# A change to a kernel

A Trainium2 kernel in raw Bass for eight cores. Each change is traced through the code before it is run; then its result is given, and at the end why.

## The inputs

From the reference program:

~~~python
kernel_name = 'mk_sandwich_d1_jaxref_1024_7beb0c'
def setup_inputs(seed: int = 0):
    np.random.seed(seed)
    _w = jnp.asarray
    def _L0_attn_setup():
        import jax, jax.numpy as jnp
        import numpy as np
        NUM_HEADS = 16
        HEAD_DIM = 64
        DIM = NUM_HEADS * HEAD_DIM
        SCALE = HEAD_DIM ** (-0.25)
        key = jax.random.key(seed)
        ks = jax.random.split(key, 6)
        B, L = (2, 2048)
        s = DIM ** (-0.5)
        return {'x': jax.random.normal(ks[0], (B, L, DIM), dtype=jnp.float32), 'Wq': jax.random.normal(ks[1], (DIM, DIM), dtype=jnp.float32) * s, 'Wk': jax.random.normal(ks[2], (DIM, DIM), dtype=jnp.float32) * s, 'Wv': jax.random.normal(ks[3], (DIM, DIM), dtype=jnp.float32) * s, 'Wo': jax.random.normal(ks[4], (DIM, DIM), dtype=jnp.float32) * s, 'bo': jnp.zeros((DIM,), dtype=jnp.float32)}
    _L0_attn_in = _L0_attn_setup()
    def _L0_ffn_setup():
        import jax, jax.numpy as jnp
        import numpy as np
        D_IN, D_HID = (1024, 4096)
        def _ternary(key, shape):
            return jax.random.randint(key, shape, -1, 2).astype(jnp.float32)
        def _tlin(x, w, s):
            return jnp.einsum('bsi,oi->bso', x, w) * s
        key = jax.random.key(seed)
        ks = jax.random.split(key, 12)
        inv = lambda fan: 1.0 / np.sqrt(fan).astype(np.float32)
        return {'x': jax.random.normal(ks[0], (4, 2048, D_IN), dtype=jnp.float32), 'w1_w': _ternary(ks[1], (D_HID, D_IN)), 'w1_s': jax.random.uniform(ks[2], (D_HID,), dtype=jnp.float32) * inv(D_IN), 'w2_w': _ternary(ks[3], (D_HID, D_IN)), 'w2_s': jax.random.uniform(ks[4], (D_HID,), dtype=jnp.float32) * inv(D_IN), 'h1_w': _ternary(ks[5], (D_HID, D_HID)), 'h1_s': jax.random.uniform(ks[6], (D_HID,), dtype=jnp.float32) * inv(D_HID), 'h2_w': _ternary(ks[7], (D_HID, D_HID)), 'h2_s': jax.random.uniform(ks[8], (D_HID,), dtype=jnp.float32) * inv(D_HID), 'w3_w': _ternary(ks[9], (D_IN, D_HID)), 'w3_s': jax.random.uniform(ks[10], (D_IN,), dtype=jnp.float32) * inv(D_HID)}
    _L0_ffn_in = _L0_ffn_setup()
    _d = {
        "L0_attn_x": _L0_attn_in["x"],
        "L0_attn_Wq": _L0_attn_in["Wq"],
        "L0_attn_Wk": _L0_attn_in["Wk"],
        "L0_attn_Wv": _L0_attn_in["Wv"],
        "L0_attn_Wo": _L0_attn_in["Wo"],
        "L0_attn_bo": _L0_attn_in["bo"],
        "L0_ffn_w1_w": _L0_ffn_in["w1_w"],
        "L0_ffn_w1_s": _L0_ffn_in["w1_s"],
        "L0_ffn_w2_w": _L0_ffn_in["w2_w"],
        "L0_ffn_w2_s": _L0_ffn_in["w2_s"],
        "L0_ffn_h1_w": _L0_ffn_in["h1_w"],
        "L0_ffn_h1_s": _L0_ffn_in["h1_s"],
        "L0_ffn_h2_w": _L0_ffn_in["h2_w"],
        "L0_ffn_h2_s": _L0_ffn_in["h2_s"],
        "L0_ffn_w3_w": _L0_ffn_in["w3_w"],
        "L0_ffn_w3_s": _L0_ffn_in["w3_s"],
    }
    _x0 = _d["L0_attn_x"]
    _d["L0_attn_x"] = jax.random.normal(jax.random.fold_in(jax.random.key(seed), 1), (8, 4096, 1024), dtype=_x0.dtype)
    del _x0
    return _d
~~~

## The kernel

This version passes the check below. Parts that the changes do not touch are left out, as marked.

~~~python
import contextlib
import numpy as np
import concourse.bass as bass
import concourse.mybir as mybir
from concourse.bass_utils import run_bass_kernel_spmd
F32 = mybir.dt.float32
BF16 = mybir.dt.bfloat16
I32 = mybir.dt.int32
AF = mybir.ActivationFunctionType
ALU = mybir.AluOpType
EPS = 1e-5
T, D, HID, NHP = 4096, 1024, 4096, 8
DC = D // 128
HC = HID // 128
NU = T // 128
NB = T // 512
NP = NB * NHP
BPP = 16
NK = NP * BPP
NSLOT = 5
def make_order():
    base = []
    def group(key, n):
        base.append(("mm", key, n))
    def point(*what):
        base.append(("at",) + what)
    for u in range(4):
        base.append(("T", u))
    for g in range(NB):
        todo = [("K", 0, g)] + [("V", 0, 4 * g + i) for i in range(4)]
        if g == 0:
            todo.append(("Q", 0, 0))
        for i, key in enumerate(todo):
            group(key, DC)
            if g + 1 < NB and i < 4:
                base.append(("T", 4 * (g + 1) + i))
    late = [("Q", hp, g) for g in (2, 3, 4) for hp in range(NHP)]
    early = [("Q", hp, g) for g in (1, 5, 6, 7) for hp in range(NHP)]
    for key in [("K", 1, g) for g in range(6)]:
        group(key, DC)
    for hp in range(NHP):
        point("pair", hp)
        todo = []
        if hp < NHP - 1:
            todo += [("K", hp + 1, g) for g in range(0 if hp else 6, NB)] + [("Q", hp + 1, 0)]
        if hp < 3:
            todo += [("V", 1, c) for c in range(11 * hp, min(11 * hp + 11, NU))]
        else:
            n = 4 if hp < NHP - 1 else 16
            todo += early[4 * (hp - 3):4 * (hp - 3) + n]
        for key in todo:
            group(key, DC)
    for key in late[:8]:
        group(key, DC)
    late = late[8:]
    for b in range(NB + 1):
        def between(i):
            if b:
                group(("W", b - 1, i // 4, i % 4), HC)
            else:
                for key in late[2 * i:2 * i + 2]:
                    group(key, DC)
        if b < NB:
            point("z", b)
            for t in range(4):
                group(("Z", b, 0, t), NHP)
            for t in range(4):
                group(("Z", b, 1, t), NHP)
                if t:
                    point("res", b, t - 1)
            between(0)
            point("res", b, 3)
            point("ln2", b, 0)
            between(1)
            point("ln2", b, 1)
            group(("X", b, 0), 1)
            between(2)
            point("ln2", b, 2)
            group(("X", b, 1), 1)
            between(3)
            point("ln2", b, 3)
            group(("X", b, 2), 1)
            between(4)
            group(("X", b, 3), 1)
            between(5)
            between(6)
            between(7)
        else:
            for i in range(8):
                between(i)
            break
        if b:
            point("ln3", b - 1)
        for s in range(HC // 4 + 1):
            if s < HC // 4:
                for i in range(4):
                    group(("U", b, 4 * s + i), DC)
                    if b and s == 1:
                        point("fin", b - 1, i)
            if s:
                for i in range(4):
                    group(("G", b, 4 * s - 4 + i), DC)
        for s in range(2):
            for oc in range(HC):
                group(("H", b, s, oc), HC)
    point("ln3", NB - 1)
    for t in range(4):
        point("fin", NB - 1, t)
    z_at, pair_at, p = {}, [], 0
    for it in base:
        if it[0] == "mm":
            p += it[2]
        elif it[:2] == ("at", "z"):
            z_at[it[2]] = p
        elif it[:2] == ("at", "pair"):
            pair_at.append(p)
    fall = []
    lead, gap = 8, 10
    for b in range(NB):
        end = z_at[b] - lead * gap - 16
        if b == 0:
            to = pair_at[1:] + [end]
            for hp in range(NHP):
                fall += [pair_at[hp] + i * (to[hp] - pair_at[hp]) // BPP for i in range(BPP)]
        else:
            fall += [start + i * gap for i in range(lead)]
            first = start + lead * gap
            n = NHP * BPP - lead
            fall += [first + i * (end - first) // n for i in range(n)]
        start = end
    for i in range(lead):
        fall.append(start + i * gap)
    order, p, k = [], 0, 0
    due, after = [], []
    def bursts():
        nonlocal k
        while k < len(fall) and fall[k] <= p:
            order.append(("B", k))
            for a in after:
                if a[1] < 2:
                    order.append(("at", "recip", a[0], a[1]))
                else:
                    order.append(("at", "scale", a[0]))
                a[1] += 1
            after[:] = [a for a in after if a[1] < 3]
            if k >= BPP and k % BPP == 3:
                due.append(k // BPP - 1)
            k += 1
    for it in base:
        if it[0] != "mm":
            order.append(it)
            continue
        for i in due:
            order.append(("mm", ("N", i), 0, 1))
            after.append([i, 0])
        due.clear()
        lo = 0
        for j in range(it[2]):
            n = len(order)
            if k < len(fall) and fall[k] <= p:
                if j > lo:
                    order.append(("mm", it[1], lo, j))
                    lo = j
                bursts()
            p += 1
        order.append(("mm", it[1], lo, it[2]))
    assert k == len(fall) and not due and not after
    return order
GROUP_LEN = {"K": DC, "Q": DC, "V": DC, "Z": NHP, "X": 1, "N": 1, "U": DC, "G": DC,
             "H": HC, "W": HC}
def build_program():
    ORDER = make_order()
    FX, EVN, kq, KQ = {}, {}, 0, {}
    n_act = n_dve = 0
    for it in ORDER:
        if it[0] == "mm" and it[3] == GROUP_LEN[it[1][0]]:
            key = it[1]
            FX[key] = len(FX)
            if key[0] in "KQV":
                n_act += 1
                EVN[key] = n_act
                if key[0] in "KQ":
                    KQ[key] = kq
                    kq += 1
            else:
                n_dve += 1
                EVN[key] = n_dve
    BY_FX = {i: key for key, i in FX.items()}
    WB = {}
    for what in ([("wo", i) for i in range(2)]
                 + [(w, s) for s in range(HC // 4) for w in ("w1", "w2")]
                 + [(w, oc) for w in ("h1", "h2") for oc in range(HC)]
                 + [("w3", i) for i in range(8)]):
        WB[what] = len(WB)
    USES = {}
    SLABS = []
    def slab_of(key, j):
        kind = key[0]
        if kind == "Z":
            return key[1], "wo", key[2]
        if kind == "U":
            return key[1], "w1", key[2] // 4
        if kind == "G":
            return key[1], "w2", key[2] // 4
        if kind == "H":
            return key[1], ("h1", "h2")[key[2]], key[3]
        return key[1], "w3", key[2] * 4 + j // 8
    for it in ORDER:
        if it[0] == "mm" and it[1][0] in "ZUGHW":
            for j in range(it[2], it[3]):
                use = slab_of(it[1], j)
                if use not in USES:
                    USES[use] = len(SLABS)
                    SLABS.append(None)
                SLABS[USES[use]] = (use[1:], it[1], j)
    nc = bass.Bass("TRN2", target_bir_lowering=False)
    x_h = nc.dram_tensor("x", [T, D], F32, kind="ExternalInput").ap()
    wk_h = nc.dram_tensor("Wk", [128, NHP * D], F32, kind="ExternalInput").ap()
    wq_h = nc.dram_tensor("Wq", [128, NHP * D], F32, kind="ExternalInput").ap()
    wv_h = nc.dram_tensor("Wv", [2, 128, DC * 512], F32, kind="ExternalInput").ap()
    bo_h = nc.dram_tensor("bo", [D], F32, kind="ExternalInput").ap()
    w_h = {"wo": nc.dram_tensor("Wo", [2, 128, 4096], F32, kind="ExternalInput").ap()}
    for nm, n in (("w1", HC // 4), ("w2", HC // 4), ("h1", HC), ("h2", HC), ("w3", 8)):
        w_h[nm] = nc.dram_tensor(nm + "w", [n, 128, 4096], F32, kind="ExternalInput").ap()
    scl_h = {nm: nc.dram_tensor(nm + "s", [128, HC], F32, kind="ExternalInput").ap()
             for nm in ("w1", "w2", "h1", "h2")}
    w3s_h = nc.dram_tensor("w3s", [D], F32, kind="ExternalInput").ap()
    out_h = nc.dram_tensor("out", [T, D], F32, kind="ExternalOutput").ap()
    k_s = nc.dram_tensor("k_s", [NHP, 128, T], BF16, kind="Internal").ap()
    q_s = nc.dram_tensor("q_s", [NHP, 128, T], BF16, kind="Internal").ap()
    v_s = nc.dram_tensor("v_s", [NHP, 128, T], BF16, kind="Internal").ap()
    y_s = nc.dram_tensor("y_s", [T, D], F32, kind="Internal").ap()
    wb_s = nc.dram_tensor("wb_s", [len(WB), 128, 4096], BF16, kind="Internal").ap()
    with contextlib.ExitStack() as top:
        top.enter_context(nc.allow_low_precision(reason="bf16 matmul operand staging"))
        base = (nc.sbuf_base + 31) // 32 * 32
        top.enter_context(nc.sbuf_tensor("arena", [128, 207 * 512], BF16))
        def at(name, cols, dt, kb):
            return nc.alloc_sbuf_tensor_at(name, [128, cols], dt, offset=base + int(kb * 1024))
        def sem(name):
            return top.enter_context(nc.semaphore(name))
# ... lines 242 to 247 left out
        oS, rs = at("oS", 512, F32, 54), at("rs", 512, F32, 56)
        oT = at("oT", NHP * 512, BF16, 58)
        lnT = at("lnT", DC * 512, BF16, 66)
        HBa = at("HBa", HC * 512, BF16, 74)
        HBb = at("HBb", HC * 512, BF16, 106)
        ftm = at("ftm", 4 * D, F32, 106)
        zb = [at(f"zb{t}", D, F32, 122 + 4 * t) for t in range(4)]
        tmpg = [at(f"tmpg{i}", 2048, F32, 122 + 8 * i) for i in range(2)]
        slab = [at(f"slab{i}", 4096, BF16, 138 + 8 * i) for i in range(NSLOT)]
        stmp = [at(f"stmp{i}", 2048, BF16, 178 + 4 * i) for i in range(2)]
        htmp = [at(f"htmp{i}", 1024, F32, 178 + 4 * i) for i in range(2)]
        xy = [at(f"xy{i}", D, F32, 186 + 4 * i) for i in range(2)]
        bo_sb, s3b = at("bo_sb", D, F32, 194), at("s3b", D, F32, 198)
        lnT1 = [at(f"lnT1_{g}", DC * 512, BF16, 74 + 8 * g) for g in range(NB)]
        wk, wq = at("wk", NHP * D, BF16, 138), at("wq", NHP * D, BF16, 162)
        wv = at("wv", DC * 512, BF16, 154)
        xr = [xy[0], xy[1], at("xr2", D, F32, 24), at("xr3", D, F32, 28)]
        l2tm = [at("l2tm0", D, BF16, 178), at("l2tm1", D, BF16, 180)]
# ... lines 266 to 276 left out
        bst3 = at("bst3", 12, F32, 204 + 3 / 16)
        mv1 = at("mv1", 8, F32, 204 + 4 / 16)
        rs1 = at("rs1", 8, F32, 204 + 5 / 16)
        mvz = at("mvz", 8, F32, 204 + 6 / 16)
        rsz = at("rsz", 8, F32, 204 + 7 / 16)
        mv2 = at("mv2", 8, F32, 204 + 8 / 16)
        rs2 = at("rs2", 8, F32, 204 + 9 / 16)
        mv3 = at("mv3", 8, F32, 204 + 10 / 16)
        rs3 = at("rs3", 8, F32, 204 + 11 / 16)
        PS = top.enter_context(nc.psum_tensor("PS", [128, 8 * 512], F32))
        def bank(i):
            return PS[:, i * 512:(i + 1) * 512]
        def bank16(i):
            return bank(i).bitcast(BF16)
        def gbank(key):
            return 6 + FX[key] % 2
        iota_done, consts_done = sem("iota_done"), sem("consts_done")
        x_ld = [sem(f"x_ld{i}") for i in range(4)]
        s1_st, s1_v, s1_a, s1_r, ln1_n = (sem("s1_st"), sem("s1_v"), sem("s1_a"), sem("s1_r"),
                                          sem("ln1_n"))
        t1_tr, t1_ev = sem("t1_tr"), sem("t1_ev")
        wk_ld = [sem("wk_ld0"), sem("wk_ld")]
        wq_ld = [sem("wq_ld0"), sem("wq_ld")]
        wv_ld = sem("wv_ld")
        cast = [sem(f"cast{i}") for i in range(4)]
        slab_ld = [sem(f"slab_ld{i}") for i in range(NSLOT)]
        g_mm, a_ev, d_ev, w_free = sem("g_mm"), sem("a_ev"), sem("d_ev"), sem("w_free")
        kst_st = [sem(f"kst_st{i}") for i in range(4)]
        vst_st = [sem(f"vst_st{i}") for i in range(2)]
        kv_ld = [sem(f"kv_ld{i}") for i in range(2)]
        s_mm, p_exp, p_sum, o_done, os_ev = (sem("s_mm"), sem("p_exp"), sem("p_sum"),
                                             sem("o_done"), sem("os_ev"))
        os_c = sem("os_c")
        hi_ev, lo_s, lo_ev, rs_r, o_norm = (sem("hi_ev"), sem("lo_s"), sem("lo_ev"),
                                            sem("rs_r"), sem("o_norm"))
        xy_ld = [sem(f"xy_ld{i}") for i in range(2)]
        xy_use = sem("xy_use")
        c_ld = sem("c_ld")
        z_st, z_v, z_a, z_r, z_n = (sem("z_st"), sem("z_v"), sem("z_a"), sem("z_r"), sem("z_n"))
        l2_st, l2_v, l2_a, l2_r, l2_n = (sem("l2_st"), sem("l2_v"), sem("l2_a"), sem("l2_r"),
                                         sem("l2_n"))
        l3_st, l3_v, l3_a, l3_r, l3_n = (sem("l3_st"), sem("l3_v"), sem("l3_a"), sem("l3_r"),
                                         sem("l3_n"))
        y_st = [sem(f"y_st{t}") for t in range(4)]
        silu_ev, gelu_ev, out_st = sem("silu_ev"), sem("gelu_ev"), sem("out_st")
        def drained(key):
            return (a_ev if key[0] in "KQV" else d_ev), EVN[key]
        def done(key):
            return g_mm, FX[key] + 1
        def ends(it):
            return it[0] == "mm" and it[3] == GROUP_LEN[it[1][0]]
        def released(n):
            what, key, j = SLABS[n]
            if key[0] == "W" and j % 32 != 31:
                return w_free, key[1] * 6 + key[2] * 3 + j // 8 + 1
            return done(key)
        def x_use(b, t):
            return 8 * b - 4 + t if b else t
        def f_use(b, t):
            return (8 * b + 8 if b < NB - 1 else 8 * NB - 4) + t
        def sync_prog(e):
            for nm in ("w1", "w2", "h1", "h2"):
# ... lines 339 to 341 left out
            def load_pair(i):
                b, hp = divmod(i, NHP)
                if b == 0:
                    for r in range(2):
                        e.wait_ge(vst_st[r], 16 * 4 * (hp // 4 + 1))
                last = max(KQ["Q", hp, b], KQ["K", hp, NB - 1])
                for r in range(4):
                    e.wait_ge(kst_st[r], 16 * len(range(r, last + 1, 4)))
                if i >= 2:
                    e.wait_ge(o_done, i - 1)
                e.dma_start(kT[i % 2][:, :], k_s[hp]).then_inc(kv_ld[i % 2], 16)
                e.dma_start(qT[i % 2][:, :], q_s[hp][:, b * 512:(b + 1) * 512]) \
                    .then_inc(kv_ld[i % 2], 16)
                e.dma_start(vt[i % 2][:, :], v_s[hp]).then_inc(kv_ld[i % 2], 16)
            def load_x(b, t):
                m = x_use(b, t)
                u = 4 * b + t
                if m >= 2:
                    e.wait_ge(xy_use, m - 1)
                e.dma_start(xy[m % 2][:, :], x_h[u * 128:(u + 1) * 128, :]) \
                    .then_inc(xy_ld[m % 2], 16)
            def load_y(b, t):
                m = f_use(b, t)
                u = 4 * b + t
                e.wait_ge(y_st[t], 16 * (b + 1))
                e.wait_ge(xy_use, m - 1)
                e.dma_start(xy[m % 2][:, :], y_s[u * 128:(u + 1) * 128, :]) \
                    .then_inc(xy_ld[m % 2], 16)
            for it in ORDER:
                if it[0] == "T":
                    u = it[1] + 4
                    if u < NU:
                        e.wait_ge(ln1_n, u - 3)
                        e.dma_start(xr[u % 4][:, :], x_h[u * 128:(u + 1) * 128, :]) \
                            .then_inc(x_ld[u % 4], 16)
                    if u == NU + 3:
                        e.dma_start(bo_sb[:, :], bo_h[None, :].to_broadcast([128, D])) \
                            .then_inc(c_ld, 16)
                        e.dma_start(s3b[:, :], w3s_h[None, :].to_broadcast([128, D])) \
                            .then_inc(c_ld, 16)
                elif it[0] == "B":
                    i, s = divmod(it[1], BPP)
                    if i + 1 < NP and s == (13 if i + 1 < NHP else 1):
                        load_pair(i + 1)
                elif it[0] == "mm" and ends(it):
                    key = it[1]
                    if key[0] in "KQ":
                        dst = (k_s if key[0] == "K" else q_s)[key[1]]
                        r = KQ[key] % 4
                        e.wait_ge(*drained(key))
                        e.dma_start(dst[:, key[2] * 512:(key[2] + 1) * 512], kst[r][:, :]) \
                            .then_inc(kst_st[r], 16)
                        if key == ("K", 1, 0):
                            load_pair(0)
                    elif key[0] == "V" and key[2] % 4 == 3:
                        half, c = key[1:]
                        e.wait_ge(*drained(key))
                        e.dma_start(
                            v_s[4 * half:4 * half + 4].rearrange("n p c -> p n c")
                            [:, :, (c - 3) * 128:(c + 1) * 128],
                            vst[c // 4 % 2][:, :].rearrange("p (n c) -> p n c", n=4)) \
                            .then_inc(vst_st[c // 4 % 2], 16)
                    elif key[0] == "Z" and key[2:] == (0, 0):
                        load_x(key[1], 0)
                        load_x(key[1], 1)
                    elif key[0] == "W" and key[2:] == (1, 1):
                        load_y(key[1], 0)
                        load_y(key[1], 1)
                elif it[:2] == ("at", "res"):
                    b, t = it[2:]
                    u = 4 * b + t
# ... lines 413 to 416 left out
                elif it[:2] == ("at", "fin"):
                    b, t = it[2:]
                    u = 4 * b + t
                    e.wait_ge(xy_use, f_use(b, t) + 1)
                    e.dma_start(out_h[u * 128:(u + 1) * 128, :], ftm[:, t * D:(t + 1) * D]) \
                        .then_inc(out_st, 16)
                    if t < 2:
                        load_y(b, t + 2)
            e.wait_ge(out_st, 16 * NU)
        def gpsimd_prog(e):
            e.iota(iden_i[:, :], [[1, 128]], base=0, channel_multiplier=-1) \
                .then_inc(iota_done, 1)
            e.wait_ge(iota_done, 1)
            e.tensor_single_scalar(ident[:, :], iden_i[:, :], 0, ALU.is_equal) \
                .then_inc(consts_done, 1)
            e.memset(ones[:, :], 1.0).then_inc(consts_done, 1)
            e.memset(cst[:, 0:1], EPS).then_inc(consts_done, 1)
            e.dma_start(wk[:, 0:D], wk_h[:, 0:D]).then_inc(wk_ld[0], 16)
            e.dma_start(wv[:, :], wv_h[0]).then_inc(wv_ld, 16)
            e.dma_start(wq[:, 0:D], wq_h[:, 0:D]).then_inc(wq_ld[0], 16)
            e.dma_start(wk[:, D:], wk_h[:, D:]).then_inc(wk_ld[1], 16)
            e.dma_start(wq[:, D:], wq_h[:, D:]).then_inc(wq_ld[1], 16)
            e.wait_ge(*done(("V", 0, NU - 1)))
            e.dma_start(wv[:, :], wv_h[1]).then_inc(wv_ld, 16)
            for what, n in WB.items():
                if n >= 4:
                    e.wait_ge(cast[n % 4], 16 * (n // 4))
                e.dma_start(wb_s[n], w_h[what[0]][what[1]]).then_inc(cast[n % 4], 16)
            for n in range(len(SLABS)):
                if n >= NSLOT:
                    e.wait_ge(*released(n - NSLOT))
                elif n < 2:
                    e.wait_ge(*done(("K", NHP - 1, NB - 1)))
                elif n == 2:
                    e.wait_ge(*done(("V", 1, NU - 1)))
                else:
                    e.wait_ge(*done(("Q", NHP - 1, 4)))
                m = WB[SLABS[n][0]]
                if n < len(WB):
                    e.wait_ge(cast[m % 4], 16 * (m // 4 + 1))
                e.dma_start(slab[n % NSLOT][:, :], wb_s[m]).then_inc(slab_ld[n % NSLOT], 16)
        def tensor_prog(e):
            def weights(key, j):
                n = USES[slab_of(key, j)]
                e.wait_ge(slab_ld[n % NSLOT], 16 * (n // NSLOT + 1))
                return slab[n % NSLOT]
            def group_mm(key, j):
                kind, i = key[0], FX[key]
                out = bank(6 + i % 2)
                last = GROUP_LEN[kind] - 1
                if j == 0 and i >= 2:
                    e.wait_ge(*drained(BY_FX[i - 2]))
                if kind in "KQ":
                    hp, g = key[1:]
                    if j == 0:
                        e.wait_ge(t1_ev, 4 * (g + 1))
                        e.wait_ge((wk_ld if kind == "K" else wq_ld)[min(hp, 1)], 16)
                    w = wk if kind == "K" else wq
                    lhsT = w[:, hp * D + j * 128:hp * D + (j + 1) * 128]
                    rhs = lnT1[g][:, j * 512:(j + 1) * 512]
                elif kind == "V":
                    half, c = key[1:]
                    if j == 0:
                        e.wait_ge(t1_ev, 4 * (c // 4) + 4)
                        e.wait_ge(wv_ld, 16 * (half + 1))
# ... lines 482 to 484 left out
                elif kind == "Z":
                    b, oh, t = key[1:]
                    if j == 0 and oh == 0 and t == 0:
                        e.wait_ge(o_norm, NHP * (b + 1))
                    w = weights(key, j) if j == 0 else slab[USES[slab_of(key, j)] % NSLOT]
                    lhsT = oT[:, j * 512 + t * 128:j * 512 + t * 128 + 128]
                    rhs = w[:, j * 512:(j + 1) * 512]
                elif kind in "UG":
                    b, oc = key[1:]
                    if kind == "U" and j == 0 and oc == 0:
                        e.wait_ge(*drained(("X", b, 3)))
                    w = weights(key, j) if j == 0 else slab[USES[slab_of(key, j)] % NSLOT]
                    o = (oc % 4 * DC + j) * 128
                    lhsT, rhs = w[:, o:o + 128], lnT[:, j * 512:(j + 1) * 512]
                elif kind == "H":
                    b, s, oc = key[1:]
                    if oc == 0:
                        if s == 0:
                            e.wait_ge(*drained(("G", b, j)))
                        elif j % 2 == 0:
                            e.wait_ge(gelu_ev, HC * b + j // 2 + 1)
                    w = weights(key, j) if j == 0 else slab[USES[slab_of(key, j)] % NSLOT]
                    src = (HBa, HBb)[s]
                    lhsT, rhs = w[:, j * 128:(j + 1) * 128], src[:, j * 512:(j + 1) * 512]
                elif kind == "W":
                    b, half, t = key[1:]
                    if j == 0 and half == 0 and t == 0:
                        e.wait_ge(gelu_ev, HC * (b + 1))
                    w = weights(key, j) if j % 8 == 0 else slab[USES[slab_of(key, j)] % NSLOT]
                    lhsT = HBa[:, j * 512 + t * 128:j * 512 + t * 128 + 128]
                    rhs = w[:, j % 8 * 512:j % 8 * 512 + 512]
                elif kind == "X":
                    b, t = key[1:]
                    e.wait_ge(l2_n, 4 * b + t + 1)
                    for c in range(DC):
                        tr = e.transpose(bank16(6 + i % 2)[:, c * 128:(c + 1) * 128],
                                         l2tm[t % 2][:, c * 128:(c + 1) * 128], ident[:, :])
                    tr.then_inc(g_mm, 1)
                    return
                else:
                    e.wait_ge(lo_ev, key[1] + 1)
                    for part in range(2):
                        for h in range(2):
                            mm = e.matmul(out[64 * h:64 * h + 64, :], ones[:, :],
                                          (hi, lo)[part][:, h * 512:(h + 1) * 512],
                                          start=(part == 0), stop=(part == 1))
                    mm.then_inc(g_mm, 1)
                    return
                mm = e.matmul(out, lhsT, rhs, start=(j == 0), stop=(j == last))
                if j == last:
                    mm.then_inc(g_mm, 1)
                elif kind == "W" and key[3] == 3 and j % 8 == 7:
                    mm.then_inc(w_free, 1)
            def burst(k):
                if k > NK:
# ... lines 540 to 542 left out
                if k < NK:
                    i, s = divmod(k, BPP)
                    if s == 0:
                        e.wait_ge(kv_ld[i % 2], 48 * (i // 2 + 1))
                    for c in range(2):
                        for m in range(2):
                            for h in range(2):
                                o = (2 * s + c) * 128 + 64 * m
                                mm = e.matmul(
                                    bank(2 * c + h)[64 * m:64 * m + 64, :],
                                    kT[i % 2][64 * h:64 * h + 64, o:o + 64],
                                    qT[i % 2][64 * h:64 * h + 64, :], start=True, stop=True)
                    mm.then_inc(s_mm, 1)
                if k:
                    i, s = divmod(k - 1, BPP)
                    if s == 0 and i:
                        e.wait_ge(os_ev, i)
                    for c in range(2):
                        for h in range(2):
                            for r in range(2):
                                o = (2 * s + c) * 128 + 64 * h
                                mm = e.matmul(
                                    bank(4 + r)[64 * h:64 * h + 64, :],
                                    vt[i % 2][64 * r:64 * r + 64, o:o + 64],
                                    pt[(k - 1) % 2][64 * r:64 * r + 64,
                                                    c * 1024 + h * 512:c * 1024 + h * 512 + 512],
                                    start=(s == 0 and c == 0), stop=(s == BPP - 1 and c == 1))
                    if s == BPP - 1:
                        mm.then_inc(o_done, 1)
            e.wait_ge(consts_done, 3)
            for it in ORDER:
                if it[0] == "T":
                    u = it[1]
                    e.wait_ge(ln1_n, u + 1)
                    if u >= 2:
                        e.wait_ge(t1_ev, u - 1)
                    for j in range(DC):
                        tr = e.transpose(bank16(u % 2)[:, j * 128:(j + 1) * 128],
                                         l2tm[u % 2][:, j * 128:(j + 1) * 128], ident[:, :])
                    tr.then_inc(t1_tr, 1)
                elif it[0] == "mm":
                    for j in range(it[2], it[3]):
                        group_mm(it[1], j)
                elif it[0] == "B":
                    burst(it[1])
        def scalar_prog(e):
            def rstd(var, tmp, dst, a_sem, a_val, r_sem):
                e.activation(tmp, var, AF.Ln, bias=cst[:, 0:1]).then_inc(a_sem, 1)
                e.wait_ge(a_sem, a_val)
                e.activation(dst, tmp, AF.Exp, scale=-0.5).then_inc(r_sem, 1)
            def rstd_1(u):
                k = u % 4
                e.wait_ge(s1_v, u + 1)
                if u >= 4:
                    e.wait_ge(ln1_n, u - 3)
                rstd(mv1[:, 2 * k + 1:2 * k + 2], rs1[:, 2 * k:2 * k + 1],
                     rs1[:, 2 * k + 1:2 * k + 2], s1_a, u + 1, s1_r)
            def rstd_z(b, t):
                m = 4 * b + t
                e.wait_ge(z_v, m + 1)
                if b:
                    e.wait_ge(z_n, m - 3)
                rstd(mvz[:, 2 * t + 1:2 * t + 2], rsz[:, 2 * t:2 * t + 1],
                     rsz[:, 2 * t + 1:2 * t + 2], z_a, m + 1, z_r)
            def rstd_2(b, t):
                m = 4 * b + t
                e.wait_ge(l2_v, m + 1)
                if b:
                    e.wait_ge(l2_n, m - 3)
                rstd(mv2[:, 2 * t + 1:2 * t + 2], rs2[:, 2 * t:2 * t + 1],
                     rs2[:, 2 * t + 1:2 * t + 2], l2_a, m + 1, l2_r)
            def rstd_3(b):
                e.wait_ge(l3_v, 4 * (b + 1))
                if b:
                    e.wait_ge(l3_n, 4 * b)
                rstd(mv3[:, :].rearrange("p (t k) -> p t k", k=2)[:, :, 1], rs3[:, 0:4],
                     rs3[:, 4:8], l3_a, b + 1, l3_r)
            def silu(b, s):
                m = b * (HC // 4) + s
                e.wait_ge(*drained(("U", b, 4 * s + 3)))
                if s >= 2:
                    e.wait_ge(*drained(("G", b, 4 * s - 5)))
                if b == 0 and s == 1:
                    for r in range(4):
                        e.wait_ge(kst_st[r], 16 * len(range(r, len(KQ), 4)))
                e.activation(stmp[s % 2][:, :], tmpg[s % 2][:, :], AF.Silu).then_inc(silu_ev, 1)
            def gelu(b, s, oc):
                dst = (HBb, HBa)[s]
                e.wait_ge(*drained(("H", b, s, oc)))
                if s == 0 and oc == 1 and b:
                    e.wait_ge(out_st, 16 * 4 * b)
                if s == 1 and oc == 1:
                    e.wait_ge(*done(("H", b, 0, HC - 1)))
                e.activation(dst[:, (oc - 1) * 512:(oc + 1) * 512], htmp[oc // 2 % 2][:, :],
                             AF.Gelu).then_inc(gelu_ev, 1)
            e.wait_ge(consts_done, 3)
            rstd_1(0)
            rstd_1(1)
            late = None
            n_b = sum(1 for it in ORDER if it[0] == "B")
            for it in ORDER:
                if it[0] == "T":
                    u = it[1]
# ... lines 646 to 652 left out
                elif it[0] == "B":
                    k = it[1]
                    if k < NK:
# ... lines 656 to 658 left out
                        e.activation(pt[k % 2][:, :], PS[:, 0:2048], AF.Exp,
                                     scale=0.125).then_inc(p_exp, 1)
                    if late:
                        gelu(*late)
                        late = None
                    n_b -= 1
                elif ends(it):
                    key = it[1]
                    if key[0] in "KQ":
                        m = KQ[key]
                        e.wait_ge(*done(key))
                        if m >= 4:
                            e.wait_ge(kst_st[m % 4], 16 * (m // 4))
                        e.copy(kst[m % 4][:, :], bank(gbank(key))).then_inc(a_ev, 1)
                    elif key[0] == "V":
                        half, c = key[1:]
                        m = half * 8 + c // 4
                        e.wait_ge(*done(key))
                        if m >= 2 and c % 4 == 0:
                            e.wait_ge(vst_st[m % 2], 16 * (m // 2))
                        dst = vst[m % 2][:, :].rearrange("p (n c) -> p n c", n=4) \
                            [:, :, c % 4 * 128:c % 4 * 128 + 128]
                        e.copy(dst, bank(gbank(key)).rearrange("p (n c) -> p n c", n=4)) \
                            .then_inc(a_ev, 1)
                    elif key[0] == "U" and key[2] % 4 == 3:
                        silu(key[1], key[2] // 4)
                    elif key[0] == "H" and key[3] % 2:
                        if late:
                            gelu(*late)
                        late = key[1:]
                        if n_b == 0 or key[3] == HC - 1:
                            gelu(*late)
                            late = None
                    elif key[0] == "Z" and key[2] == 1:
                        rstd_z(key[1], key[3])
                elif it[:2] == ("at", "ln2"):
                    rstd_2(*it[2:])
                elif it[:2] == ("at", "ln3"):
                    rstd_3(it[2])
        def vector_prog(e):
            def stats(bst, src, mv, st_sem, n, v_sem):
                for k in range(2):
                    e.bn_stats(bst[:, 6 * k:6 * k + 6], src[:, k * 512:(k + 1) * 512]) \
                        .then_inc(st_sem, 1)
                e.wait_ge(st_sem, 2 * n + 2)
                e.bn_aggr(mv, bst[:, :].rearrange("p (k c) -> p k c", c=6)).then_inc(v_sem, 1)
            def normalize(dst, src, mean, rstd, done):
                e.tensor_scalar(dst, src, mean, rstd, ALU.subtract, ALU.mult).then_inc(done, 1)
            def stats_1(u):
                k = u % 4
                e.wait_ge(x_ld[k], 16 * (u // 4 + 1))
                if u >= 4:
                    e.wait_ge(ln1_n, u - 3)
                if u:
                    e.wait_ge(s1_v, u)
                stats(bst1, xr[k], mv1[:, 2 * k:2 * k + 2], s1_st, u, s1_v)
            def norm_1(u):
                k = u % 4
                e.wait_ge(s1_r, u + 1)
                if u >= 2:
                    e.wait_ge(t1_tr, u - 1)
                normalize(l2tm[u % 2][:, :], xr[k][:, :], mv1[:, 2 * k:2 * k + 1],
                          rs1[:, 2 * k + 1:2 * k + 2], ln1_n)
            def sums(k, c):
                p = pt[k % 2][:, c * 1024:(c + 1) * 1024]
                a = acc[:, c * 1024:(c + 1) * 1024]
                e.wait_ge(p_exp, k + 1)
                if k % BPP == 0:
                    if k:
                        e.wait_ge(lo_ev, k // BPP)
                    e.tensor_copy(a, p).then_inc(p_sum, 1)
                else:
                    e.wait_ge(p_sum, 2 * (k - 1) + c + 1)
                    e.tensor_add(a, a, p).then_inc(p_sum, 1)
            def o_out(i):
                e.wait_ge(o_done, i + 1)
                if i:
                    e.wait_ge(o_norm, i)
                e.tensor_copy(oS[:, :], bank(4)).then_inc(os_c, 1)
                e.wait_ge(os_c, i + 1)
                e.tensor_add(oS[:, :], oS[:, :], bank(5)).then_inc(os_ev, 1)
            def sum_hi(i):
                e.wait_ge(p_sum, 2 * BPP * (i + 1))
                if i:
                    e.wait_ge(*done(("N", i - 1)))
                e.tensor_add(hi[:, :], acc[:, 0:1024], acc[:, 1024:2048]).then_inc(hi_ev, 1)
            def sum_lo(i):
                e.wait_ge(hi_ev, i + 1)
                e.tensor_sub(acc[:, 0:1024], acc[:, 0:1024], hi[:, :]).then_inc(lo_s, 1)
                e.wait_ge(lo_s, i + 1)
                e.tensor_add(lo[:, :], acc[:, 0:1024], acc[:, 1024:2048]).then_inc(lo_ev, 1)
            def drain(key):
                kind = key[0]
                src = bank(gbank(key))
                e.wait_ge(*done(key))
                if kind == "N":
                    if key[1]:
                        e.wait_ge(o_norm, key[1])
                    e.tensor_copy(rs[:, :], src).then_inc(d_ev, 1)
                elif kind == "U":
                    b, oc = key[1:]
# ... lines 760 to 834 left out
            def norm_2(b, t):
                m = 4 * b + t
                e.wait_ge(l2_r, m + 1)
                if t >= 2:
                    e.wait_ge(*done(("X", b, t - 2)))
                normalize(l2tm[t % 2][:, :], zb[t][:, :], mv2[:, 2 * t:2 * t + 1],
                          rs2[:, 2 * t + 1:2 * t + 2], l2_n)
            def finish(b, t):
                m = 4 * b + t
                n = f_use(b, t)
                f = ftm[:, t * D:(t + 1) * D]
                e.wait_ge(l3_r, b + 1)
                normalize(f, f, mv3[:, 2 * t:2 * t + 1], rs3[:, 4 + t:5 + t], l3_n)
                e.wait_ge(l3_n, m + 1)
                e.wait_ge(xy_ld[n % 2], 16 * (n // 2 + 1))
                e.tensor_add(f, f, xy[n % 2][:, :]).then_inc(xy_use, 1)
# ... lines 851 to 858 left out
            for it in ORDER:
# ... lines 860 to 889 left out
                elif it[:2] == ("at", "scale"):
# ... lines 891 to 893 left out
                    if b:
                        e.wait_ge(*done(("Z", b - 1, 1, 3)))
                    e.tensor_mul(oT[:, hp * 512:(hp + 1) * 512], oS[:, :],
                                 rs[:, :]).then_inc(o_norm, 1)
# ... lines 898 to 911 left out
def _get_program():
    if not _prog_cache:
        _prog_cache[0] = build_program()
    return _prog_cache[0]
def kernel(**inputs):
    x = np.ascontiguousarray(np.asarray(inputs["L0_attn_x"], dtype=np.float32))
    B = x.shape[0]
    assert x.shape[1:] == (T, D)
    nc = _get_program()
    def arr(k):
        return np.ascontiguousarray(np.asarray(inputs[k], dtype=np.float32))
    def slabs(k, per):
        w = arr(k)
        No, Ni = w.shape
        w = w.reshape(No // (128 * per), per, 128, Ni // 128, 128)
        return np.ascontiguousarray(w.transpose(0, 4, 1, 3, 2)).reshape(
            No // (128 * per), 128, per * Ni)
    def cols(k):
        return np.ascontiguousarray(arr(k).reshape(-1, 128).T)
    def by_cols(k, width):
        w = arr(k).reshape(D // 128, 128, D // width, width)
        return w.transpose(2, 1, 0, 3)
    def by_pair(k):
        return np.ascontiguousarray(by_cols(k, 128).transpose(1, 0, 2, 3)).reshape(128, -1)
    def halves(k):
        return np.ascontiguousarray(by_cols(k, 512)).reshape(2, 128, -1)
# ... lines 938 to 949 left out
    res = run_bass_kernel_spmd(nc, in_maps, core_ids=list(range(B)))
    return np.stack([r["out"] for r in res.results]).astype(np.float32)
~~~

## The check

Each version is built for the chip and then run in the instruction-level simulator with its race detector on. The run must end, and the outputs must be finite and agree with the reference within bounds. A version can fail by a data race, a semaphore race, a deadlock, NaN or inf, wrong values, a read of memory that it has not written, or a refusal by the build. The simulator fills memory that was never written with NaN and refuses most reads of bytes that still belong to an earlier tile.

## Change 1, to the kernel above

~~~diff
--- before.py
+++ after.py
@@ -34,8 +34,8 @@
             group(key, DC)
             if g + 1 < NB and i < 4:
                 base.append(("T", 4 * (g + 1) + i))
-    late = [("Q", hp, g) for g in (2, 3, 4) for hp in range(NHP)]
-    early = [("Q", hp, g) for g in (1, 5, 6, 7) for hp in range(NHP)]
+    late = [("Q", hp, g) for g in (2, 3, 4, 5) for hp in range(NHP)]
+    early = [("Q", hp, g) for g in (1, 6, 7) for hp in range(NHP)]
     for key in [("K", 1, g) for g in range(6)]:
         group(key, DC)
     for hp in range(NHP):
@@ -46,8 +46,8 @@
         if hp < 3:
             todo += [("V", 1, c) for c in range(11 * hp, min(11 * hp + 11, NU))]
         else:
-            n = 4 if hp < NHP - 1 else 16
-            todo += early[4 * (hp - 3):4 * (hp - 3) + n]
+            n = 2 if hp < NHP - 1 else 16
+            todo += early[2 * (hp - 3):2 * (hp - 3) + n]
         for key in todo:
             group(key, DC)
     for key in late[:8]:
@@ -58,31 +58,34 @@
             if b:
                 group(("W", b - 1, i // 4, i % 4), HC)
             else:
-                for key in late[2 * i:2 * i + 2]:
+                for key in late[3 * i:3 * i + 3]:
                     group(key, DC)
         if b < NB:
             point("z", b)
             for t in range(4):
                 group(("Z", b, 0, t), NHP)
-            for t in range(4):
-                group(("Z", b, 1, t), NHP)
-                if t:
-                    point("res", b, t - 1)
+            group(("Z", b, 1, 0), NHP)
             between(0)
+            point("res", b, 0)
+            group(("Z", b, 1, 1), NHP)
+            between(1)
+            point("ln2", b, 0)
+            point("res", b, 1)
+            group(("Z", b, 1, 2), NHP)
+            between(2)
+            group(("X", b, 0), 1)
+            point("ln2", b, 1)
+            point("res", b, 2)
+            group(("Z", b, 1, 3), NHP)
+            between(3)
+            group(("X", b, 1), 1)
+            point("ln2", b, 2)
             point("res", b, 3)
-            point("ln2", b, 0)
-            between(1)
-            point("ln2", b, 1)
-            group(("X", b, 0), 1)
-            between(2)
-            point("ln2", b, 2)
-            group(("X", b, 1), 1)
-            between(3)
+            between(4)
+            group(("X", b, 2), 1)
             point("ln2", b, 3)
-            group(("X", b, 2), 1)
-            between(4)
+            between(5)
             group(("X", b, 3), 1)
-            between(5)
             between(6)
             between(7)
         else:
@@ -106,30 +109,29 @@
     point("ln3", NB - 1)
     for t in range(4):
         point("fin", NB - 1, t)
-    z_at, pair_at, p = {}, [], 0
+    z_at, h_at, pair_at, p = {}, {}, [], 0
     for it in base:
         if it[0] == "mm":
+            if it[1][0] == "H" and it[1][2:] == (0, 0):
+                h_at[it[1][1]] = p
             p += it[2]
         elif it[:2] == ("at", "z"):
             z_at[it[2]] = p
         elif it[:2] == ("at", "pair"):
             pair_at.append(p)
     fall = []
-    lead, gap = 8, 10
+    lead = 12
     for b in range(NB):
+        gap = 16 if b else 10
         end = z_at[b] - lead * gap - 16
         if b == 0:
-            to = pair_at[1:] + [end]
+            to = [pair_at[0]] + [p + 3 * DC for p in pair_at[1:]] + [end]
             for hp in range(NHP):
-                fall += [pair_at[hp] + i * (to[hp] - pair_at[hp]) // BPP for i in range(BPP)]
+                fall += [to[hp] + i * (to[hp + 1] - to[hp]) // BPP for i in range(BPP)]
         else:
-            fall += [start + i * gap for i in range(lead)]
-            first = start + lead * gap
             n = NHP * BPP - lead
-            fall += [first + i * (end - first) // n for i in range(n)]
-        start = end
-    for i in range(lead):
-        fall.append(start + i * gap)
+            fall += [h_at[b - 1] + i * (end - h_at[b - 1]) // n for i in range(n)]
+        fall += [end + i * gap for i in range(lead)]
     order, p, k = [], 0, 0
     due, after = [], []
     def bursts():
@@ -213,6 +215,17 @@
                     USES[use] = len(SLABS)
                     SLABS.append(None)
                 SLABS[USES[use]] = (use[1:], it[1], j)
+    FIRST = {}
+    for it in ORDER:
+        if it[0] == "mm" and it[1][0] in "ZUGHW":
+            for j in range(it[2], it[3]):
+                FIRST.setdefault(USES[slab_of(it[1], j)], (it[1], j))
+    def from_input(n):
+        return SLABS[n][1][1] <= WB[SLABS[n][0]] % 3
+    def kept(n):
+        return SLABS[n][1][1] == WB[SLABS[n][0]] % 3
+    def n_kept(n):
+        return sum(kept(i) for i in range(n % NSLOT, n + 1, NSLOT))
     nc = bass.Bass("TRN2", target_bir_lowering=False)
     x_h = nc.dram_tensor("x", [T, D], F32, kind="ExternalInput").ap()
     wk_h = nc.dram_tensor("Wk", [128, NHP * D], F32, kind="ExternalInput").ap()
@@ -298,7 +311,7 @@
         wk_ld = [sem("wk_ld0"), sem("wk_ld")]
         wq_ld = [sem("wq_ld0"), sem("wq_ld")]
         wv_ld = sem("wv_ld")
-        cast = [sem(f"cast{i}") for i in range(4)]
+        slab_st = [sem(f"slab_st{i}") for i in range(NSLOT)]
         slab_ld = [sem(f"slab_ld{i}") for i in range(NSLOT)]
         g_mm, a_ev, d_ev, w_free = sem("g_mm"), sem("a_ev"), sem("d_ev"), sem("w_free")
         kst_st = [sem(f"kst_st{i}") for i in range(4)]
@@ -381,10 +394,19 @@
                             .then_inc(c_ld, 16)
                 elif it[0] == "B":
                     i, s = divmod(it[1], BPP)
-                    if i + 1 < NP and s == (13 if i + 1 < NHP else 1):
+                    if i + 1 < NP and s == (11 if i + 1 < NHP else 1):
                         load_pair(i + 1)
-                elif it[0] == "mm" and ends(it):
+                elif it[0] == "mm":
                     key = it[1]
+                    if key[0] in "ZUGHW":
+                        for j in range(it[2], it[3]):
+                            n = USES[slab_of(key, j)]
+                            if FIRST[n] == (key, j) and kept(n):
+                                e.wait_ge(slab_ld[n % NSLOT], 16 * (n // NSLOT + 1))
+                                e.dma_start(wb_s[WB[SLABS[n][0]]], slab[n % NSLOT][:, :]) \
+                                    .then_inc(slab_st[n % NSLOT], 16)
+                    if not ends(it):
+                        continue
                     if key[0] in "KQ":
                         dst = (k_s if key[0] == "K" else q_s)[key[1]]
                         r = KQ[key] % 4
@@ -438,23 +460,20 @@
             e.dma_start(wq[:, D:], wq_h[:, D:]).then_inc(wq_ld[1], 16)
             e.wait_ge(*done(("V", 0, NU - 1)))
             e.dma_start(wv[:, :], wv_h[1]).then_inc(wv_ld, 16)
-            for what, n in WB.items():
-                if n >= 4:
-                    e.wait_ge(cast[n % 4], 16 * (n // 4))
-                e.dma_start(wb_s[n], w_h[what[0]][what[1]]).then_inc(cast[n % 4], 16)
             for n in range(len(SLABS)):
                 if n >= NSLOT:
                     e.wait_ge(*released(n - NSLOT))
+                    if kept(n - NSLOT):
+                        e.wait_ge(slab_st[n % NSLOT], 16 * n_kept(n - NSLOT))
                 elif n < 2:
                     e.wait_ge(*done(("K", NHP - 1, NB - 1)))
                 elif n == 2:
                     e.wait_ge(*done(("V", 1, NU - 1)))
                 else:
-                    e.wait_ge(*done(("Q", NHP - 1, 4)))
-                m = WB[SLABS[n][0]]
-                if n < len(WB):
-                    e.wait_ge(cast[m % 4], 16 * (m // 4 + 1))
-                e.dma_start(slab[n % NSLOT][:, :], wb_s[m]).then_inc(slab_ld[n % NSLOT], 16)
+                    e.wait_ge(*done(("Q", NHP - 1, 5)))
+                what = SLABS[n][0]
+                src = w_h[what[0]][what[1]] if from_input(n) else wb_s[WB[what]]
+                e.dma_start(slab[n % NSLOT][:, :], src).then_inc(slab_ld[n % NSLOT], 16)
         def tensor_prog(e):
             def weights(key, j):
                 n = USES[slab_of(key, j)]
~~~

### Trace

1. The diff, hunk by hunk.
- `late`/`early`: Q groups of g=5 move from `early` to `late`; `n` per pair becomes 2, and `between` takes three late groups.
- Block order: `Z(b,1,t)`, `between`, `res`, `ln2` and `X` are interleaved; banks 6/7, `zb`, `l2tm`, `xy`, `ftm`.
- `fall`: `lead` 12, gap 16 (10 in block 0), a shift of 3*DC, start at `h_at`.
- `FIRST`, `from_input`, `kept`, `n_kept`: new build-time tables.
- `cast` semaphores are replaced by five `slab_st`.
- Sync: `load_pair` at s=11; stores slab to `wb_s`; `ends` becomes a `continue`.
- GpSimd: the DRAM cast loop goes; slabs load from the f32 input or `wb_s`; the gate becomes Q(7,5).

2. Are all Q groups still issued once? `late` has 32: 8 before the block loop, then `late[3*i:3*i+3]` for i=0..7 takes 24. `early` has 24: hp=3..6 take indices 0..7 (all g=1), hp=7 takes 8..23. Complete. The last Q is ("Q",7,5) in `between(7)`, matching the new gate for slots 3 and 4, which lie over `wq` (162 to 178 KiB).

3. Is `lnT1[5]` overwritten while late Q groups read it? It spans 114 to 122 KiB, under `ftm` and `HBb`. `zb` starts at 122, over `lnT1[6]` and `lnT1[7]`, whose Q groups stay before `point("z",0)`, as do K and V. `ftm` takes W results and no W group exists in block 0; gelu writes `HBb` only after H. TensorE matmuls complete in program order, so a later group's `g_mm` covers the earlier reads. Closed.

4. The burst count. Block 0 gives 128+12=140; blocks 1 to 7 give 116+12=128 each; the total is 1036 = NK+12. The last lead begins at k=1024, so k=1027 makes N(63) due with eight bursts left. Is `fall` ascending? For hp=7, z is at pair_at[7]+128+64=+192, so end=+192-120-16=+56; `to[7]`=+24. Sixteen bursts at spacing 2 run +24..+54, then leads +56..+166. For b≥1, z_at-h_at=64*32=2048 and end=+1840: spacing about 15.9, leads to +2016. Ascending.

5. Does N and its scale fall before Z? Block 0: k=131 at +86, N at the group boundary +88, bursts +96, +106, +116 do recip, recip, scale; z is at +192. Block b≥1: the due burst is at 1840+48=1888, inside group 59 at its j=0, so N enters at 1920, then 1920, 1936, 1952 give recip, recip, scale, before 2048. For pair 6 in the tight stretch: due at +30, N at +32, scale at +36 (k=118), before `o_out(7)` can need `o_norm`. The assertion on `after` holds.

6. Does sync meet `load_pair` before it issued the Q/K stores it waits for? hp=0 section: K and Q end at 24; burst s=11 is at 11*136//16=93. hp=1: end 72, burst 24+110. hp=2: end 72, burst 24+104=128. hp=3..6: section length 88, burst 24+60=84 against 72. V half 1 ends in section 2, before load_pair(4). `o_done >= i-1` refers to an earlier burst each time. Block 1 needs g=1 (early), block 2's first load is at burst 241 in H(0), after every late Q. Closed.

7. Slab slots with Z split around W. First uses are wo0=n, wo1=n+1, w3_0..3=n+2..n+5. Five slots: n+5 takes wo0's, released by Z(b,0,3). wo1 is released at Z(b,1,3), before `between(3)`; w3_4=n+6 is first used in `between(4)`. w3_5 needs w3_0, released by `w_free` during W(.,0,3). No cycle; exactly five are live.

8. `wb_s` ordering. WB has 2+16+32+32+8=90 entries. For m=1: blocks 0 and 1 read `w_h`, block 1 stores, block 2 reads `wb_s`. Sync waits `slab_ld[n%5] >= 16*(n//5+1)` and stores; GpSimd waits `slab_st` at `16*n_kept(n-NSLOT)` before load n in that slot. Thus the store lands before the slot is overwritten, and before the same queue issues the far later read of `wb_s[m]`. The full count means landed data, as the Trainium skill says in its DMA page. Two stores on one `slab_st` are separated by such a wait, so no count is shared. The f32-to-bf16 load on GpSimd is legal: casting belongs to SWDGE per the same page.

9. Could the new sync waits close a cycle? Sync at FIRST[n] waits for load n, which waits for release of n-5 and store n-5, both earlier in ORDER. TensorE itself needs load n at that point. At W(b-1,0,0) sync waits for w3_0..3; w3_3 needs only wo0's release and store. The N and X keys bypass the store block, and split items fall to `continue` without skipping any "at" branch. Closed.

10. The interleaved block: scalar meets rstd_z(b,1) at Z(b,1,1), then rstd_2(b,0) at ln2(b,0); vector meets drain Z(b,1,1), ln2(b,0), res(b,1). If `z_v` came from `residual`, scalar would wait for res(b,1) while vector's norm_2(b,0) waited for `l2_r`: a cycle. Where `z_v` rises is left out (drain and residual). The placement of rstd_z at the Z end, with no scalar branch at "res", is consistent with stats in the Z drain, and then l2 stats in res(b,0) precede ln2(b,0). This stays the unseen point; no printed line shows the cycle.

11. Remaining order. ln2(b,2) waits X(b,0) and ln2(b,3) waits X(b,1), both earlier. load_y(b-1,0/1) at W(b-1,1,1), in `between(5)`, needs residuals 2 and 3; res(b,3) precedes `between(4)`. x tile 2 loads around res(b,0), where the lines are partly left out; load_x needs `xy_use` 8b-3, which that residual gives.

12. `l2tm[0]` shares 178 KiB with `htmp[0]`. Is the last gelu read finished before norm_2(b,0)? W(b-1,0,0) waits `gelu_ev >= HC*b`, and vector drains it in `between(0)`, before ln2(b,0). `ftm` is written by that earlier W drain after H(.,1) has finished with `HBb`, by TensorE order. Closed.

13. Weighing. No printed line gives a fault. The riskiest new access is the slab store and reread of `wb_s`, closed by `e.wait_ge(slab_st[n % NSLOT], 16 * n_kept(n - NSLOT))`. The residual risk is a deadlock in the interleaved norms through left-out lines. The forecast is a pass.

Verdict before the run: it passes the check (chance of passing: 79 in 100).

### Result

The version passed the check. It also gave the right result on a Trainium2 chip.

## Why change 1 passed

A near version deadlocked:

~~~text
DeadlockException: Deadlock detected!
simulate(): machine quiescent with 5 timeline(s) still parked — deadlock:
  Core 0: SP waits for an instruction of its own.
  Core 0: SP is stuck at I-350 (EventSemaphore, just after kernel.py:414): kst_st0 (Sem132) is 176 and must be >= 192. SP I-359 (DMACopy, kernel.py:414) would add 16, but comes 9 instructions after this wait, on the same engine; 20 more instructions would add to it.
  Core 0: DVE is stuck at I-50381 (EventSemaphore, just before kernel.py:756): o_done (Sem143) is 3 and must be >= 4. PE I-5676 (Matmult, kernel.py:583) would add 1, but comes 16 instructions after I-5660, where PE is stuck; 60 more instructions would add to it.
[cut]
~~~

From that version to this one:

~~~diff
--- before.py
+++ after.py
@@ -126,7 +126,7 @@
         end = z_at[b] - lead * gap - 16
         if b == 0:
-            to = pair_at[1:] + [end]
+            to = [pair_at[0]] + [p + 3 * DC for p in pair_at[1:]] + [end]
             for hp in range(NHP):
-                fall += [pair_at[hp] + i * (to[hp] - pair_at[hp]) // BPP for i in range(BPP)]
+                fall += [to[hp] + i * (to[hp + 1] - to[hp]) // BPP for i in range(BPP)]
         else:
             n = NHP * BPP - lead
@@ -395,5 +395,5 @@
                 elif it[0] == "B":
                     i, s = divmod(it[1], BPP)
-                    if i + 1 < NP and s == (13 if i + 1 < NHP else 1):
+                    if i + 1 < NP and s == (11 if i + 1 < NHP else 1):
                         load_pair(i + 1)
                 elif it[0] == "mm":
~~~

The place that could most easily have broken is the pair load in `sync_prog`. SyncE runs its stream in order, and `load_pair` waits for `kst_st` counts from its own earlier K and Q stores. So the burst that triggers the load must stand in `ORDER` after the last K or Q group of that pair.

Section 3 shrank from 13 groups to 11, because `n` went from 4 to 2: 88 matmuls instead of 104. The store of ("Q", 4, 0) still follows matmul 72. Numbering the `KQ` stores puts it at index 44, so `kst_st0` must reach 12 × 16 = 192, the value in the message.

In the near version the trigger was s = 13, at 13·88//16 = 71. That is one matmul before the group ends, so SP waited at 176 for I-359, nine instructions later on its own queue. The stuck `o_done` at 3 fits: pair 3 was unfinished.

Here the bursts of pair 3 begin 3·DC = 24 later and the trigger is s = 11: 24 + 60 = 84, after 72. The line `to = [pair_at[0]] + [p + 3 * DC for p in pair_at[1:]] + [end]` keeps it right; s = 11 alone would give 60 (not run). In the kernel before the change the longer section protected it: 13·104//16 = 84. The rule comes from the code and the message.

The trace in hindsight. The forecast was right. Step 6 decided it: "burst 24+60=84 against 72" is the exact margin that the near version missed with 71.

Step 9 has a false clause: "at W(b-1,0,0) sync waits for w3_0..3". The wait stands under `kept(n)`. Those slabs are `WB` 82 to 85, so block 0 waits for one, block 1 for two, block 2 for one, and later blocks for none. Its "w3_3 needs only wo0's release and store" is loose too: wo0 is `WB` 0, kept only in block 0, where no W group runs, so that load waits for no store. The conclusion that no cycle arises stands.

Step 10 rested on left-out lines about where `z_v` rises, and step 11 partly so for the load of x tile 2. The simulator pass and the chip run settle that neither order deadlocks.

To carry over. When a change shortens a section of a shared issue order, recompute where each trigger falls against the last store that its wait counts, if both sit on the same in-order queue; here one matmul decided it.
